# A change to a kernel

A Trainium2 kernel in raw Bass. Each change is traced through the code before it is run; then its result is given, and at the end why.

## The inputs

From the reference program:

~~~python
kernel_name = 'mk_sandwich_d1_jaxref_r2_320b6b'
_drawn_inputs = setup_inputs
def setup_inputs(seed: int=0):
    np.random.seed(seed)
    _w = jnp.asarray
    def _L0_attn_setup():
        import jax, jax.numpy as jnp
        import numpy as np
        D_MODEL = 512
        NUM_HEADS = 16
        HEAD_DIM = D_MODEL // NUM_HEADS
        ALPHA = 1.0
        key = jax.random.key(seed)
        ks = jax.random.split(key, 9)
        B, T, D = (2, 1024, D_MODEL)
        s = 1.0 / np.sqrt(D)
        inp = {'x': jax.random.normal(ks[0], (B, T, D), dtype=jnp.float32), 'Wq': jax.random.uniform(ks[1], (D, D), jnp.float32, -s, s), 'bq': jax.random.uniform(ks[2], (D,), jnp.float32, -s, s), 'Wk': jax.random.uniform(ks[3], (D, D), jnp.float32, -s, s), 'bk': jax.random.uniform(ks[4], (D,), jnp.float32, -s, s), 'Wv': jax.random.uniform(ks[5], (D, D), jnp.float32, -s, s), 'bv': jax.random.uniform(ks[6], (D,), jnp.float32, -s, s), 'Wo': jax.random.uniform(ks[7], (D, D), jnp.float32, -s, s), 'bo': jax.random.uniform(ks[8], (D,), jnp.float32, -s, s)}
        return inp
    _L0_attn_in = _L0_attn_setup()
    def _L0_ffn_setup():
        import jax, jax.numpy as jnp
        import numpy as np
        IN_FEATURES = 512
        ACT_BITS = 4
        def _hadamard(size: int) -> np.ndarray:
            h = np.array([[1.0]], dtype=np.float64)
            while h.shape[0] < size:
                h = np.block([[h, h], [h, -h]])
            return (h / np.sqrt(size)).astype(np.float32)
        def _quantize_activations(x, bits=ACT_BITS):
            pos = 2 ** (bits - 1) - 1
            neg = 2 ** (bits - 1)
            scale = jnp.clip(jnp.max(jnp.abs(jax.lax.stop_gradient(x)), axis=-1, keepdims=True), 1e-05) / pos
            q = jnp.clip(jnp.round(x / scale), -neg, pos) * scale
            return x + jax.lax.stop_gradient(q - x)
        def _ternary_quantize_ste(w):
            scale = jnp.clip(jnp.mean(jnp.abs(jax.lax.stop_gradient(w)), axis=1, keepdims=True), 1e-05)
            n = w / scale
            tern = jnp.where(n > 0.5, 1.0, jnp.where(n < -0.5, -1.0, 0.0))
            q = tern * scale
            return w + jax.lax.stop_gradient(q - w)
        key = jax.random.key(seed)
        k1, k2 = jax.random.split(key)
        x = jax.random.normal(k1, (8, 4096, IN_FEATURES), dtype=jnp.float32)
        bound = 1.0 / np.sqrt(IN_FEATURES)
        weight = jax.random.uniform(k2, (512, IN_FEATURES), dtype=jnp.float32, minval=-bound, maxval=bound)
        return {'x': x, 'weight': weight}
    _L0_ffn_in = _L0_ffn_setup()
    _d = {'L0_attn_x': _L0_attn_in['x'], 'L0_attn_Wq': _L0_attn_in['Wq'], 'L0_attn_bq': _L0_attn_in['bq'], 'L0_attn_Wk': _L0_attn_in['Wk'], 'L0_attn_bk': _L0_attn_in['bk'], 'L0_attn_Wv': _L0_attn_in['Wv'], 'L0_attn_bv': _L0_attn_in['bv'], 'L0_attn_Wo': _L0_attn_in['Wo'], 'L0_attn_bo': _L0_attn_in['bo'], 'L0_ffn_weight': _L0_ffn_in['weight']}
    _x0 = _d['L0_attn_x']
    _d['L0_attn_x'] = jax.random.normal(jax.random.fold_in(jax.random.key(seed), 1), (8, 1024, 512), dtype=_x0.dtype)
    del _x0
    return _d
def setup_inputs(seed=0):
    import zlib
    import numpy as np
    out = dict(_drawn_inputs(seed))
    spreads = {}
    factors = {}
    for name, (base, spread) in spreads.items():
        noise = np.random.default_rng([zlib.crc32(name.encode()), seed]).standard_normal(out[name].shape)
        drawn = base * np.exp(spread * noise) if base else spread * noise
        out[name] = jnp.asarray(drawn.astype(out[name].dtype))
    for name, factor in factors.items():
        out[name] = (out[name] * factor).astype(out[name].dtype)
    return out
~~~

## The kernel

This version passes the check below. Parts that the changes do not touch are left out, as marked.

~~~python
from contextlib import ExitStack
import concourse.bass as bass
from concourse import mybir
P = 128
B, T, D = 8, 1024, 512
NH, HD = 16, 32
TT = T // P
KC = D // P
HALF = T // 2
EPS = 1e-5
QMAX = 7.0
ROUND = 1.5 * 2.0 ** 23
SCALE = float(HD) ** -0.5
HAD = float(D) ** -0.5
LOW = -3.0e38
PRIME = 1
SX, SW = 2.0 ** 4, 2.0 ** 6
SQ = SX * SW
SS = SQ * SQ
RP = 3 * HD
# ... lines 21 to 25 left out
TP = 2
W2 = TP * P
# ... lines 28 to 34 stand in the diff
BACKW = 24
BW = BACKW + SUB
# ... lines 37 to 42 left out
AX_X = mybir.AxisListType.X
AX_XY = mybir.AxisListType.XY
def until(eng, sem, value):
    if value > 0:
        eng.wait_ge(sem, value)
def fast_path(nc, x, wqT, wkT, wvT, woT, bq, bk, bv, bo, wff, had16, identity, window, ident16,
              rows_const, headsel, out, flag_sb):
    with ExitStack() as ctx:
        def sb(name, shape, dt):
            return ctx.enter_context(nc.sbuf_tensor("f_" + name, shape, dt))
        def sem(name):
            return ctx.enter_context(nc.semaphore("f_" + name))
        def ps(name):
            return ctx.enter_context(nc.psum_tensor("f_" + name, [P, D], F32))
        ps_st = [ps("st0"), ps("st1")]
        ps_o = [ps("o0"), ps("o1")]
        ps_job = [ps(f"job{i}") for i in range(4)]
        def bank(kind, i=0):
            return ps_job[ORDER.index((kind, i)) % 4]
        W = {n: (sb(f"w{n}h", [P, KC, D], F16), sb(f"w{n}l", [P, KC, D], F16)) for n in "qkvo"}
        had = sb("had", [P, KC, D], F16)
        ternT = sb("ternT", [P, KC, D], BF16)
        xT = [(sb(f"xTh{i}", [P, KC, W2], F16), sb(f"xTl{i}", [P, KC, W2], F16)) for i in range(2)]
        OT = [(sb(f"OTh{i}", [P, KC, W2], F16), sb(f"OTl{i}", [P, KC, W2], F16)) for i in range(2)]
        stacks = [sb(f"stacks{i}", [P, 2, NH, W2], F16) for i in range(3)]
# ... lines 68 to 72 left out
        ident = sb("ident", [P, P], F32)
        identh = sb("identh", [P, P], F16)
        identb = sb("identb", [P, P], BF16)
        window_sb = sb("window", [P, 7 * BW], BF16)
        sel = sb("sel", [P, 4, P], BF16)
        ones = sb("ones", [P, HD], F32)
        bo_bc = sb("bo_bc", [P, D], F32)
        ffscale_bc = sb("ffscale_bc", [P, D], F32)
        bias = sb("bias", [P, 3, KC], F32)
# ... lines 82 to 96 left out
        guard = sb("guard", [P, 16], F32)
# ... lines 98 to 101 left out
        f_veps, f_rstd = col(4), col(6)
# ... lines 103 to 109 left out
        ffcol = small[:, 46:62].rearrange("p (a c) -> p a c", c=KC)
        minus_half = sb("minus_half", [P, TP], F32)
        round_col = sb("round_col", [P, 1], F32)
        fst = sb("fst", [P, TP, 6], F32)
# ... lines 114 to 124 stand in the diff
        xTh_made = sem("xTh_made")
        xTl_made = sem("xTl_made")
        f_veps_made = sem("f_veps_made")
        f_rstd_made = sem("f_rstd_made")
# ... lines 129 to 180 left out
        out_done = sem("out_done")
        guard_step = sem("guard_step")
        guard_spread = sem("guard_spread")
        wide = [t[:].bitcast(F32).rearrange("p m h n -> p (m h n)").rearrange("p (a c n) -> p a c n", a=2, n=D)
                for t in stacks]
        wstage = [wide[i // 2][:, i % 2] for i in range(4)]
        ffstage, fftmp = wide[2][:, 0], wide[2][:, 1]
# ... lines 188 to 197 stand in the diff
            return t[s // PER, s % PER * W2:(s % PER + 1) * W2, :].rearrange("(t p) n -> p t n", p=P)
        def parts(s):
            return ([(s, 0, 0, P, 2 * P)] + ([(s - 1, 1, 0, 0, P)] if s % PER else [])
                    + [(s, 1, 1, 3 * P, P)])
        @block.sync
        def _(sp):
# ... lines 204 to 226 stand in the diff
                for part, which in enumerate(((0, 2), (0, 3), (1, 2))):
                    pair = slice(which[0], which[1] + 1, which[1] - which[0])
                    for r in range(4):
                        sp.dma_start(stacks[n % 3][part * HD:(part + 1) * HD, :, 4 * r:4 * r + 4, :],
                                     stage[r * HD:(r + 1) * HD, pair, :, :]).then_inc(stacked, 16)
            def max_rows(s):
                sp.wait_ge(max_kept, s + 1)
                for part in range(2):
# ... lines 235 to 241 stand in the diff
                    until(sp, x1_made, TP * (s - 1))
                    sp.dma_start(xres[:], rows_of(x, s - 1)).then_inc(xres_in, 16)
                if has(s + 3) and s + 3 >= 2:
# ... lines 245 to 250 stand in the diff
            nc.gpsimd.memset(minus_half[:], -0.5).then_inc(pool_consts, 1)
# ... lines 252 to 258 stand in the diff
            def clear_future(s, g):
                pool.wait_ge(expd, NH * s + 4 * g + 4)
# ... lines 261 to 270 left out
            def finish_out(k):
                for t in range(TP):
                    pool.wait_ge(z_normed, TP * k + t + 1)
                    nc.gpsimd.tensor_tensor(z[:, t, :], z[:, t, :], x1[k % 2][:, t, :],
# ... lines 275 to 281 stand in the diff
                if has(n):
                    square_of(n, 0)
# ... lines 284 to 297 left out
                if has(k):
                    power(x_rstd, x_veps, x_veps_made, k + 1, x_rstd_made)
                if has(s):
                    clear_future(s, 3)
# ... lines 302 to 325 stand in the diff
                                     bank("x", t)[:].rearrange("p (c n) -> p c n", c=KC), ACT.Copy,
                                     scale=SX).then_inc(xTh_made, 1)
# ... lines 328 to 333 stand in the diff
                    nc.scalar.activation(stage[:, 2 * m, g, :], bank("qk", g)[:, m * W2:(m + 1) * W2], ACT.Identity,
                                         bias=bias[:, m, g:g + 1]).then_inc(qk_high, 1)
            def keep_v(n, t):
                act.wait_ge(v_product, TP * n + t + 1)
                until(act, pv_done, 4 * (n - 1))
                nc.scalar.activation(V[n % 3][:, t, :], bank("v", t)[:], ACT.Copy, scale=1.0 / SQ).then_inc(v_kept, 1)
            def keep_max(s):
                act.wait_ge(max_turned, s + 1)
                until(act, max_in, s * 32)
                nc.scalar.activation(mrow[:], bank("max")[0:4 * NH, 0:P // 2].bitcast(F16),
                                     ACT.Copy).then_inc(max_kept, 1)
            def exps(s, g, half):
                lo = 0 if s % PER else P
                for r in (2 * half, 2 * half + 1):
# ... lines 348 to 350 left out
                    nc.scalar.activation(PT[g % 2][:, r, lo:D], ps_st[r % 2][:, lo:D], ACT.Exp,
                                         scale=1.0 / SS).then_inc(expd, 1)
            def heads_high(s, g):
                act.wait_ge(o32_made, 4 * s + g + 1)
                nc.scalar.activation(OT[s % 2][0][:, g, :], o32[:, g % 2, :],
                                     ACT.Identity, bias=bias[:, 2, g:g + 1]).then_inc(OTh_made, 1)
            def x2_high(k, t):
                act.wait_ge(x2_turned, TP * k + t + 1)
                until(act, h_product, TP * k + t - 1)
                nc.scalar.activation(x2T[0][:, :, t * P:(t + 1) * P],
                                     bank("turn", t)[:].rearrange("p (c n) -> p c n", c=KC), ACT.Copy,
                                     scale=SX).then_inc(x2h_made, 1)
            def round_levels(k, t):
                act.wait_ge(qinv_made, TP * k + t + 1)
                nc.scalar.activation(y[:, t, :], bank("h", t)[:], ACT.Identity, bias=round_col[:],
                                     scale=qinv[:, t:t + 1]).then_inc(rounded, 1)
            def keep_q(k, t):
                act.wait_ge(q_turned, TP * k + t + 1)
                until(act, f_product, TP * k + t - 1)
                nc.scalar.activation(qT[:, :, t * P:(t + 1) * P],
                                     bank("q", t)[:, 0:D // 2].bitcast(BF16).rearrange("p (c n) -> p c n", c=KC),
                                     ACT.Copy).then_inc(qT_made, 1)
            def norm_z(k):
                act.wait_ge(z_cols, k + 1)
# ... lines 375 to 384 stand in the diff
                    keep_q(k - 1, 0)
                if has(n):
                    qk_high_part(n, 1)
                if has(k - 1):
# ... lines 389 to 400 stand in the diff
                if has(k - 1):
                    norm_z(k - 1)
# ... lines 403 to 409 left out
                if has(s):
# ... lines 411 to 416 stand in the diff
                    x2_high(k, 0)
# ... lines 418 to 427 left out
                if has(m):
                    front_high(m, 1)
                if has(k):
# ... lines 431 to 471 stand in the diff
            def note(ins):
                bsteps[0] += 1
                ins.then_inc(back_step, 1)
            def settled():
                dve.wait_ge(back_step, bsteps[0])
            def front_stats(m):
                dve.wait_ge(xin_in[m % 2], (m // 2 + 1) * 16)
                for t in range(TP):
                    fnote(nc.vector.bn_stats(fst[:, t, :], xin[m % 2][:, t, :]))
                until(dve, xn_made, TP * m)
                dve.wait_ge(front_step, fsteps[0])
                for t in range(TP):
                    fnote(nc.vector.bn_aggr(f_mv[:, t, :], fst[:, t, :]))
                dve.wait_ge(front_step, fsteps[0])
                nc.vector.tensor_scalar(f_veps, f_mv[:, :, 1], EPS, None, ALU.add).then_inc(f_veps_made, 1)
            def front_norm(m):
                dve.wait_ge(f_rstd_made, m + 1)
                for t in range(TP):
                    nc.vector.tensor_scalar(xin[m % 2][:, t, :], xin[m % 2][:, t, :], f_mv[:, t, 0:1],
                                            f_rstd[:, t:t + 1], ALU.subtract, ALU.mult).then_inc(xn_made, 1)
            def front_low(m, t):
                dve.wait_ge(xTh_made, TP * m + t + 1)
                cols = slice(t * P, (t + 1) * P)
                nc.vector.scalar_tensor_tensor(xT[m % 2][1][:, :, cols],
                                               bank("x", t)[:].rearrange("p (c n) -> p c n", c=KC), SX,
                                               xT[m % 2][0][:, :, cols], ALU.mult, ALU.subtract)\
                  .then_inc(xTl_made, 1)
            def qk_low_part(n, g):
# ... lines 500 to 502 left out
                for m in range(2):
                    nc.vector.scalar_tensor_tensor(stage[:, 2 * m + 1, g, :], bank("qk", g)[:, m * W2:(m + 1) * W2],
                                                   bias[:, m, g:g + 1], stage[:, 2 * m, g, :], ALU.add,
                                                   ALU.subtract).then_inc(qk_low, 1)
            def keep_norms(n):
                dve.wait_ge(norms_product, n + 1)
                nc.vector.tensor_reduce(nmax[:, n:n + 1], bank("norms")[:], AX_X, ALU.max).then_inc(norms_kept, 1)
            def maxima(n, i):
# ... lines 511 to 513 left out
                nc.vector.tensor_reduce(rmax[:, n % 2, 4 * i:4 * i + 4],
                                        bank("s", i)[:, 0:4 * BW].rearrange("q (i k) -> q i k", k=BW),
                                        AX_X, ALU.max).then_inc(max_found, 1)
            def split_max(n):
                dve.wait_ge(max_found, 8 * n + 8)
                nc.vector.tensor_reduce(mmin[:, n:n + 1], rmax[:, n % 2, :], AX_X, ALU.min).then_inc(min_found, 1)
# ... lines 520 to 526 left out
            def normalise(s, g):
                dve.wait_ge(pv_done, 4 * s + g + 1)
                until(dve, OTl_made, 4 * s + g - 1)
                nc.vector.reciprocal(o32[:, g % 2, :], ps_o[g % 2][:, W2:D]).then_inc(recip_made, 1)
# ... lines 531 to 538 left out
            def statistics(which, src, mv):
                for t in range(TP):
                    note(nc.vector.bn_stats(bst[:, which, t, :], src[:, t, :]))
                settled()
                for t in range(TP):
                    note(nc.vector.bn_aggr(mv[:, t, :], bst[:, which, t, :]))
# ... lines 545 to 550 stand in the diff
                dve.wait_ge(y_made, TP * k + TP)
# ... lines 552 to 564 left out
            def x2_norm(k):
                dve.wait_ge(x_rstd_made, k + 1)
                for t in range(TP):
                    nc.vector.tensor_scalar(y[:, t, :], x1[k % 2][:, t, :], x_mv[:, t, 0:1], x_rstd[:, t:t + 1],
                                            ALU.subtract, ALU.mult).then_inc(x2_made, 1)
            def x2_low(k, t):
                dve.wait_ge(x2h_made, TP * k + t + 1)
                nc.vector.scalar_tensor_tensor(x2T[1][:, :, t * P:(t + 1) * P],
                                               bank("turn", t)[:].rearrange("p (c n) -> p c n", c=KC), SX,
                                               x2T[0][:, :, t * P:(t + 1) * P], ALU.mult,
                                               ALU.subtract).then_inc(x2l_made, 1)
# ... lines 576 to 587 left out
            def level(k, t):
                dve.wait_ge(rounded, TP * k + t + 1)
                nc.vector.tensor_scalar(q16[:, t, :], y[:, t, :], ROUND, QMAX, ALU.subtract,
# ... lines 591 to 598 stand in the diff
                dve.wait_ge(z_made, TP * k + TP)
# ... lines 600 to 603 left out
            def z_columns(k):
                dve.wait_ge(z_rstd_made, k + 1)
                note(nc.vector.tensor_tensor(z_mul, z_rstd, qscale, ALU.mult))
                settled()
# ... lines 608 to 619 stand in the diff
                    front_stats(m)
# ... lines 621 to 624 left out
                if has(m):
                    front_norm(m)
                if has(n):
                    qk_low_part(n, 2)
                if has(k - 1):
# ... lines 630 to 635 stand in the diff
                if has(k):
# ... lines 637 to 683 left out
            def judged(ins):
                gs[0] += 1
                ins.then_inc(guard_step, 1)
                dve.wait_ge(guard_step, gs[0])
            dve.wait_ge(norms_kept, STEPS)
# ... lines 689 to 691 left out
            dve.wait_ge(min_found, STEPS)
# ... lines 693 to 702 left out
            judged(nc.vector.tensor_reduce(g1[:, 0:1], passed[:, 0:12], AX_X, ALU.min))
# ... lines 704 to 725 stand in the diff
                    for a, b in ((0, 0), (1, 0), (0, 1)):
                        mm = pe.matmul(dst, lhs[a](c), rhs[b](c), start=(n == 0), stop=(n == 3 * KC - 1))
# ... lines 728 to 736 left out
            def claim(kind, i, step):
# ... lines 738 to 740 left out
                for before in range(at - 4, -3 * len(ORDER), -4):
                    turn, slot = divmod(before, len(ORDER))
                    kind, i = ORDER[slot]
                    if has(turn + AHEAD[kind]):
                        pe.wait_ge(*emptied[kind](turn + AHEAD[kind], i))
                        break
            def front_tile(m, t):
                claim("x", t, m)
                pe.wait_ge(xn_made, TP * m + t + 1)
                for c in range(KC):
                    mm = pe.transpose(bank("x", t)[:, c * P:(c + 1) * P], xin[m % 2][:, t, c * P:(c + 1) * P],
                                      ident[:])
                mm.then_inc(front_turned, 1)
            def qk(n, g):
# ... lines 755 to 760 stand in the diff
                                       [lambda c, h=h: w[h][:, c, g * P:(g + 1) * P] for h in range(2)],
                                       [lambda c, h=h: xT[n % 2][h][:, c, :] for h in range(2)])
# ... lines 763 to 774 stand in the diff
            def scores(n, i):
# ... lines 776 to 779 left out
                dst = bank("s", i)
# ... lines 781 to 802 left out
            def keys(s, g, half):
                if g == 0 and half == 0:
# ... lines 805 to 810 stand in the diff
                    for js, J, I, at, w in parts(s):
                        mm = pe.matmul(ps_st[r % 2][:, at:at + w], Ks[js % 3][:, h, J * P:(J + 1) * P],
                                       Qs[s % 3][:, h, I * P:I * P + w], start=True, stop=True)
                    mm.then_inc(keyed, 1)
            def weigh(s, g):
                pe.wait_ge(masked, 4 * s + g + 1)
# ... lines 817 to 822 stand in the diff
                    for summing in range(2):
                        for r in range(4):
                            rows = slice(r * HD, (r + 1) * HD)
                            mm = pe.matmul(ps_o[g % 2][rows, summing * W2 + o:summing * W2 + o + w],
# ... lines 827 to 832 left out
            def out_product(k, t):
# ... lines 834 to 839 stand in the diff
                              [lambda c, h=h: W["o"][h][:, c, :] for h in range(2)]).then_inc(y_product, 1)
            def turn_x2(k, t):
                claim("turn", t, k)
# ... lines 843 to 854 left out
            def turn_q(k, t):
                claim("q", t, k)
                pe.wait_ge(q_made, TP * k + t + 1)
                for c in range(KC):
                    mm = pe.transpose(bank("q", t)[:, 0:D // 2].bitcast(BF16)[:, c * P:(c + 1) * P],
                                      q16[:, t, c * P:(c + 1) * P], identb[:])
# ... lines 861 to 872 stand in the diff
                if has(s):
# ... lines 874 to 900 left out
                if has(s):
                    keys(s, 2, 0)
                    weigh(s, 1)
                if has(n):
                    values(n, 0)
# ... lines 906 to 916 stand in the diff
                if has(s):
                    keys(s, 3, 1)
# ... lines 919 to 941 left out
def general_path(nc, x, wqT, wkT, wvT, woT, bq, bk, bv, bo, wff, hadamard, identity, decay, maskT, rank3, out):
    with ExitStack() as ctx:
        def sb(name, shape, dt):
            return ctx.enter_context(nc.sbuf_tensor("g_" + name, shape, dt))
        def sem(name):
            return ctx.enter_context(nc.semaphore("g_" + name))
        bank = ctx.enter_context(nc.psum_tensor("g_bank", [P, 2 * T], F32))
# ... lines 949 to 952 left out
        ident = sb("ident", [P, P], F32)
        identb = sb("identb", [P, P], BF16)
# ... lines 955 to 962 left out
        bo_bc = sb("bo_bc", [P, D], F32)
        ffscale_bc = sb("ffscale_bc", [P, D], F32)
        tern = sb("tern", [P, KC, D], BF16)
        ternT = sb("ternT", [P, KC, D], BF16)
        ffcol = sb("ffcol", [P, 4, KC], F32)
        X = sb("X", [P, TT, D], F32)
        Y = sb("Y", [P, TT, D], F32)
# ... lines 970 to 989 left out
        consts_in = sem("consts_in")
        ffw_in = sem("ffw_in")
        pool_consts = sem("pool_consts")
        identb_made = sem("identb_made")
        ff_sums = sem("ff_sums")
        ff_step = sem("ff_step")
        tern_turned = sem("tern_turned")
        tern_kept = sem("tern_kept")
        ffscale_spread = sem("ffscale_spread")
        ffscale_kept = sem("ffscale_kept")
        bqs_made = sem("bqs_made")
        x_in = sem("x_in")
        out_done = sem("out_done")
# ... lines 1003 to 1038 left out
        def _(sp):
            n = 0
            for name, src in (("q", wqT), ("k", wkT), ("v", wvT), ("o", woT)):
                sp.dma_start(w_sb[name][:], src.rearrange("(c p) n -> p c n", p=P)).then_inc(consts_in, 16)
            sp.dma_start(had[:], hadamard.rearrange("(c p) n -> p c n", p=P)).then_inc(consts_in, 16)
            sp.dma_start(ident[:], identity).then_inc(consts_in, 16)
            sp.dma_start(decay_sb[:], decay).then_inc(consts_in, 16)
            sp.dma_start(maskT_sb[:], maskT).then_inc(consts_in, 16)
            sp.dma_start(key_rows[:], rank3[0]).then_inc(consts_in, 16)
            sp.dma_start(query_rows[:], rank3[1]).then_inc(consts_in, 16)
            with nc.allow_non_contiguous_dma(reason="two bias columns of 2 KiB"):
                sp.dma_start(bqk[:, 0, :], bq.rearrange("(c p) -> p c", p=P)).then_inc(consts_in, 16)
                sp.dma_start(bqk[:, 1, :], bk.rearrange("(c p) -> p c", p=P)).then_inc(consts_in, 16)
            sp.dma_start(bv_bc[:], bv.partition_broadcast(P)).then_inc(consts_in, 16)
# ... lines 1053 to 1076 left out
        def _(act):
# ... lines 1078 to 1081 left out
            for c in range(KC):
                if c >= 2:
                    act.wait_ge(ff_sums, c - 1)
                nc.scalar.activation(PT[:, c % 2, 0:D], Y[:, c, :], ACT.Abs,
                                     accum_out=ffcol[:, 0, c:c + 1]).then_inc(ff_sums, 1)
# ... lines 1087 to 1400 left out
    window = np.where(at <= il % SUB, (at - il % SUB) * SS, LOW)
    window = np.tile(window, (1, 7))
# ... lines 1403 to 1406 left out
    K, S = 2.0 ** 15, 2.0 ** 5
# ... lines 1408 to 1419 left out
    rows_const = np.repeat(np.stack([query_rows, key_rows], axis=1)[:, :, None, :], NH, axis=2).astype(np.float16)
    headsel = np.zeros((P, 4, P))
    for i in range(4):
        headsel[np.arange(P), i, HD * i + np.arange(P) // HD] = 1.0
    identity = np.eye(P, dtype=np.float32)
# ... lines 1425 to 1460 left out
~~~

## The check

Each version is built for the chip and then run in the instruction-level simulator with its race detector on. The run must end, and the outputs must be finite and agree with the reference within bounds. A version can fail by a data race, a semaphore race, a deadlock, NaN or inf, wrong values, a read of memory that it has not written, or a refusal by the build. The simulator fills memory that was never written with NaN and refuses most reads of bytes that still belong to an earlier tile.

## Change 1, to the kernel above

~~~diff
--- before.py
+++ after.py
@@ -28,7 +28,7 @@
 STEPS = B * T // W2
 PER = T // W2
 ORDER = (("qk", 0), ("max", 0), ("q", 0), ("qk", 1), ("q", 1), ("qk", 2), ("f", 0), ("qk", 3), ("f", 1), ("y", 0),
-         ("y", 1), ("v", 0), ("s", 0), ("s", 1), ("v", 1), ("turn", 0), ("turn", 1), ("norms", 0), ("s", 2), ("s", 3),
+         ("y", 1), ("v", 0), ("v", 1), ("s", 0), ("s", 1), ("turn", 0), ("turn", 1), ("norms", 0), ("s", 2), ("s", 3),
          ("x", 0), ("h", 0), ("s", 4), ("s", 5), ("s", 6), ("s", 7), ("x", 1), ("h", 1))
 AHEAD = {"x": 2, "qk": 1, "v": 1, "norms": 1, "s": 1, "max": 0, "y": -1, "turn": -1, "h": -1, "q": -2, "f": -2}
 SUB = P // 2
@@ -114,11 +114,22 @@
         bst = sb("bst", [P, 3, TP, 6], F32)
         consts_in = sem("consts_in")
         rows_in = sem("rows_in")
-        w_in = sem("w_in")
+        w_in = [sem(f"w_in{i}") for i in range(4)]
+        ff_in = sem("ff_in")
+        ident_in = sem("ident_in")
+        bias_in = sem("bias_in")
+        bo_in = sem("bo_in")
         pool_consts = sem("pool_consts")
-        setup_act = sem("setup_act")
-        setup_dve = sem("setup_dve")
-        setup_pe = sem("setup_pe")
+        identb_made = sem("identb_made")
+        w_high = sem("w_high")
+        w_low = sem("w_low")
+        bias_step = sem("bias_step")
+        ff_abs = sem("ff_abs")
+        ff_step = sem("ff_step")
+        tern_turned = sem("tern_turned")
+        tern_kept = sem("tern_kept")
+        ffscale_spread = sem("ffscale_spread")
+        ffscale_kept = sem("ffscale_kept")
         xin_in = [sem(f"xin_in{i}") for i in range(2)]
         xn_made = sem("xn_made")
         front_turned = sem("front_turned")
@@ -188,10 +199,11 @@
         fftern = PT[0][:, 0:2, :].bitcast(BF16).rearrange("p a n -> p (a n)").rearrange("p (c n) -> p c n", n=D)
         WSCALE = {"q": SW * SCALE, "k": SW, "v": SW, "o": SW}
         whole_ones = y[:, 0, 0:P]
-        WLOADS, CLOADS = 4 + 1 + 4 + 1, 4
-        SETUP_DVE = 1 + 2 * 4 + 5 + 3 + 3 * KC
-        SETUP_ACT = 1 + 4 + KC + KC + 1
+        CLOADS = 4
+        FF_STEPS = 3 + 3 * KC
         block = ctx.enter_context(nc.Block())
+        def tern_bank(c):
+            return ps_st[c // 2][:, c % 2 * W2:(c % 2 + 1) * W2].bitcast(BF16)
         def has(s):
             return 0 <= s < STEPS
         def rows_of(t, s):
@@ -204,23 +216,31 @@
             def load_front(m):
                 until(sp, front_turned, TP * (m - 1))
                 sp.dma_start(xin[m % 2][:], rows_of(x, m)).then_inc(xin_in[m % 2], 16)
-            for i, src in enumerate((wqT, wkT, wvT, woT)):
-                sp.dma_start(wstage[i], src.rearrange("(c p) n -> p c n", p=P)).then_inc(w_in, 16)
-            sp.dma_start(ffstage, wff.rearrange("(c p) n -> p c n", p=P)).then_inc(w_in, 16)
-            with nc.allow_non_contiguous_dma(reason="bias columns of 2 KiB"):
-                for i, src in enumerate((bq, bk, bv)):
-                    sp.dma_start(bias[:, i, :], src.rearrange("(c p) -> p c", p=P)).then_inc(w_in, 16)
-                sp.dma_start(guard[:, 12:16], bo.rearrange("(c p) -> p c", p=P)).then_inc(w_in, 16)
-            sp.dma_start(ident[:], identity).then_inc(w_in, 16)
+            def load_weights(i, src):
+                sp.dma_start(wstage[i], src.rearrange("(c p) n -> p c n", p=P)).then_inc(w_in[i], 16)
+            def load_bias(dst, src):
+                with nc.allow_non_contiguous_dma(reason="bias columns of 2 KiB"):
+                    sp.dma_start(dst, src.rearrange("(c p) -> p c", p=P)).then_inc(bias_in, 16)
+            def load_rows(i):
+                sp.dma_start(stacks[i][RP:P], rows_const).then_inc(rows_in, 16)
             load_front(0)
+            sp.dma_start(ident[:], identity).then_inc(ident_in, 16)
+            load_weights(0, wqT)
+            load_weights(1, wkT)
+            load_bias(bias[:, 0, :], bq)
+            load_bias(bias[:, 1, :], bk)
+            load_weights(2, wvT)
+            load_weights(3, woT)
+            load_bias(bias[:, 2, :], bv)
+            load_bias(guard[:, 12:16], bo)
+            sp.dma_start(ffstage, wff.rearrange("(c p) n -> p c n", p=P)).then_inc(ff_in, 16)
+            load_front(1)
+            sp.dma_start(sel[:], headsel).then_inc(consts_in, 16)
+            sp.dma_start(window_sb[:], window).then_inc(consts_in, 16)
             sp.dma_start(identh[:], ident16).then_inc(consts_in, 16)
             sp.dma_start(had[:], had16.rearrange("(c p) n -> p c n", p=P)).then_inc(consts_in, 16)
-            sp.dma_start(window_sb[:], window).then_inc(consts_in, 16)
-            sp.dma_start(sel[:], headsel).then_inc(consts_in, 16)
-            load_front(1)
-            sp.wait_ge(setup_dve, SETUP_DVE)
-            for t in stacks:
-                sp.dma_start(t[RP:P], rows_const).then_inc(rows_in, 16)
+            sp.wait_ge(w_low, 2)
+            load_rows(0)
             def restack(n):
                 sp.wait_ge(qk_low, 8 * n + 8)
                 until(sp, keyed, NH * (n - 1))
@@ -235,7 +255,7 @@
                     sp.dma_start(
                         Qs[s % 3][RP + part:RP + part + 1, :, :].rearrange("q h (i l) -> q (h i) l", l=P),
                         mrow[part * 2 * NH:(part + 1) * 2 * NH, :]).then_inc(max_in, 16)
-            for s in range(-2, STEPS + 1):
+            for s in range(-1, STEPS + 1):
                 if has(s):
                     max_rows(s)
                 if has(s - 1):
@@ -245,6 +265,11 @@
                     load_front(s + 3)
                 if has(s + 1):
                     restack(s + 1)
+                if s == -1:
+                    sp.wait_ge(w_low, 4)
+                    load_rows(1)
+                    sp.wait_ge(ff_step, FF_STEPS)
+                    load_rows(2)
         @block.gpsimd
         def _(pool):
             nc.gpsimd.memset(ones[:], 1.0 / SQ).then_inc(pool_consts, 1)
@@ -252,7 +277,7 @@
             nc.gpsimd.memset(round_col[:], ROUND).then_inc(pool_consts, 1)
             nc.gpsimd.memset(whole_ones, 1.0).then_inc(pool_consts, 1)
             pool.wait_ge(pool_consts, 4)
-            pool.dma_start(bo_bc[:], bo.partition_broadcast(P)).then_inc(out_done, 16)
+            pool.dma_start(bo_bc[:], bo.partition_broadcast(P)).then_inc(bo_in, 16)
             def power(dst, src, made, value, done):
                 pool.wait_ge(made, value)
                 nc.gpsimd.tensor_tensor(dst, src, minus_half[:], ALU.pow).then_inc(done, 1)
@@ -275,7 +300,8 @@
                                             ALU.add).then_inc(out_made, 1)
                 pool.wait_ge(out_made, TP * k + TP)
                 pool.dma_start(rows_of(out, k), z[:]).then_inc(out_done, 16)
-            for s in range(-2, STEPS + 2):
+            power(f_rstd, f_veps, f_veps_made, 1, f_rstd_made)
+            for s in range(-1, STEPS + 2):
                 n, m, k = s + 1, s + 2, s - 1
                 if has(m):
                     power(f_rstd, f_veps, f_veps_made, m + 1, f_rstd_made)
@@ -302,24 +328,25 @@
             pool.wait_ge(guard_step, 4)
             nc.gpsimd.partition_all_reduce(guard2[:], guard[:], P, bass.bass_isa.ReduceOp.max)\
               .then_inc(guard_spread, 1)
-            pool.wait_ge(out_done, 16 * (STEPS + 1))
+            pool.wait_ge(out_done, 16 * STEPS)
         @block.scalar
         def _(act):
-            act.wait_ge(w_in, 16 * WLOADS)
-            nc.scalar.activation(identb[:], ident[:], ACT.Copy).then_inc(setup_act, 1)
-            for i, n in enumerate("qkvo"):
-                nc.scalar.activation(W[n][0][:], wstage[i], ACT.Copy, scale=WSCALE[n]).then_inc(setup_act, 1)
-            for c in range(KC):
-                nc.scalar.activation(fftmp[:, c, :], ffstage[:, c, :], ACT.Abs,
-                                     accum_out=ffcol[:, 0, c:c + 1]).then_inc(setup_act, 1)
-            for c in range(KC):
-                act.wait_ge(setup_pe, c + 1)
-                bank_c = ps_job[c]
-                nc.scalar.activation(ternT[:, c, :], bank_c[:, 0:D // 2].bitcast(BF16),
-                                     ACT.Copy).then_inc(setup_act, 1)
-            act.wait_ge(setup_pe, KC + 1)
-            nc.scalar.activation(ffscale_bc[:], ps_o[0][:], ACT.Copy).then_inc(setup_act, 1)
-            act.wait_ge(setup_dve, SETUP_DVE)
+            act.wait_ge(pool_consts, 4)
+            def weights_high(i):
+                act.wait_ge(w_in[i], 16)
+                n = "qkvo"[i]
+                nc.scalar.activation(W[n][0][:], wstage[i], ACT.Copy, scale=WSCALE[n]).then_inc(w_high, 1)
+            def sum_ff():
+                act.wait_ge(ff_in, 16)
+                for c in range(KC):
+                    nc.scalar.activation(fftmp[:, c, :], ffstage[:, c, :], ACT.Abs,
+                                         accum_out=ffcol[:, 0, c:c + 1]).then_inc(ff_abs, 1)
+            def keep_tern():
+                act.wait_ge(tern_turned, KC)
+                for c in range(KC):
+                    nc.scalar.activation(ternT[:, c, :], tern_bank(c), ACT.Copy).then_inc(tern_kept, 1)
+                act.wait_ge(ffscale_spread, 1)
+                nc.scalar.activation(ffscale_bc[:], ps_o[0][:], ACT.Copy).then_inc(ffscale_kept, 1)
             def front_high(m, t):
                 act.wait_ge(front_turned, TP * m + t + 1)
                 nc.scalar.activation(xT[m % 2][0][:, :, t * P:(t + 1) * P],
@@ -328,6 +355,8 @@
             def qk_high_part(n, g):
                 act.wait_ge(qk_product, 4 * n + g + 1)
                 if g == 0:
+                    if n == 0:
+                        act.wait_ge(bias_step, 4)
                     until(act, stacked, n * (16 * 12))
                     until(act, squared, n * 4)
                 for m in range(2):
@@ -375,10 +404,18 @@
                 for t in range(TP):
                     nc.scalar.activation(z[:, t, :], z[:, t, :], ACT.Identity, bias=z_off[:, t:t + 1],
                                          scale=z_mul[:, t:t + 1]).then_inc(z_normed, 1)
-            for s in range(-2, STEPS + 2):
+            act.wait_ge(ident_in, 16)
+            nc.scalar.activation(identb[:], ident[:], ACT.Copy).then_inc(identb_made, 1)
+            weights_high(0)
+            front_high(0, 0)
+            front_high(0, 1)
+            weights_high(1)
+            for s in range(-1, STEPS + 2):
                 n, m, k = s + 1, s + 2, s - 1
                 if has(n):
                     qk_high_part(n, 0)
+                if s == -1:
+                    weights_high(2)
                 if has(s):
                     keep_max(s)
                 if has(k - 1):
@@ -389,12 +426,16 @@
                     keep_q(k - 1, 1)
                 if has(k):
                     heads_high(k, 3)
+                if s == -1:
+                    weights_high(3)
                 if has(n):
                     qk_high_part(n, 2)
                 if has(s):
                     exps(s, 0, 0)
                 if has(n):
                     qk_high_part(n, 3)
+                if s == -1:
+                    sum_ff()
                 if has(s):
                     exps(s, 0, 1)
                     exps(s, 1, 0)
@@ -411,6 +452,8 @@
                     exps(s, 2, 1)
                 if has(n):
                     keep_v(n, 1)
+                if s == -1:
+                    keep_tern()
                 if has(s):
                     exps(s, 3, 0)
                 if has(k):
@@ -431,41 +474,50 @@
                     round_levels(k, 1)
         @block.vector
         def _(dve):
-            made = [0]
-            def setup(ins):
-                made[0] += 1
-                ins.then_inc(setup_dve, 1)
-                dve.wait_ge(setup_dve, made[0])
-            dve.wait_ge(w_in, 16 * WLOADS)
-            dve.wait_ge(consts_in, 16 * CLOADS)
-            dve.wait_ge(out_done, 16)
-            setup(nc.vector.memset(guard[:, 4:8], 0.0))
-            for i, n in enumerate("qkvo"):
-                setup(nc.vector.tensor_reduce(guard[:, i:i + 1], wstage[i], AX_XY, ALU.max,
-                                              apply_absolute_value=True))
-                dve.wait_ge(setup_act, 2 + i)
-                setup(nc.vector.scalar_tensor_tensor(W[n][1][:], wstage[i], WSCALE[n], W[n][0][:],
-                                                     ALU.mult, ALU.subtract))
-            setup(nc.vector.tensor_reduce(guard[:, 4:5], bias[:], AX_XY, ALU.max, apply_absolute_value=True))
-            setup(nc.vector.tensor_reduce(guard[:, 5:6], guard[:, 12:16], AX_X, ALU.max,
-                                          apply_absolute_value=True))
-            setup(nc.vector.memset(guard[:, 9:16], 0.0))
-            setup(nc.vector.tensor_scalar(bias[:, 0, :], bias[:, 0, :], SQ * SCALE, None, ALU.mult))
-            setup(nc.vector.tensor_scalar(bias[:, 1:3, :], bias[:, 1:3, :], SQ, None, ALU.mult))
-            dve.wait_ge(setup_act, 1 + 4 + KC)
-            setup(nc.vector.tensor_scalar(ffcol[:, 1, :], ffcol[:, 0, :], 1.0 / D, 1e-5, ALU.mult, ALU.max))
-            setup(nc.vector.tensor_scalar(ffcol[:, 2, :], ffcol[:, 1, :], 0.5, None, ALU.mult))
-            setup(nc.vector.tensor_scalar(ffcol[:, 3, :], ffcol[:, 1, :], -0.5, None, ALU.mult))
-            for c in range(KC):
-                setup(nc.vector.tensor_scalar(fftmp[:, c, :], ffstage[:, c, :], ffcol[:, 3, c:c + 1], None,
-                                              ALU.is_lt))
-                setup(nc.vector.scalar_tensor_tensor(fftern[:, c, :], ffstage[:, c, :], ffcol[:, 2, c:c + 1],
-                                                     fftmp[:, c, :], ALU.is_gt, ALU.subtract))
-            for c in range(KC):
-                setup(nc.vector.tensor_scalar(z[:, 0, c * P:(c + 1) * P], ident[:], ffcol[:, 1, c:c + 1],
-                                              None, ALU.mult))
-            assert made[0] == SETUP_DVE, made[0]
             fsteps, bsteps = [0], [0]
+            def weights_low(i):
+                dve.wait_ge(w_high, i + 1)
+                n = "qkvo"[i]
+                nc.vector.scalar_tensor_tensor(W[n][1][:], wstage[i], WSCALE[n], W[n][0][:],
+                                               ALU.mult, ALU.subtract).then_inc(w_low, 1)
+            def scale_bias():
+                dve.wait_ge(bias_in, 16 * 4)
+                nc.vector.tensor_reduce(guard[:, 4:5], bias[:], AX_XY, ALU.max,
+                                        apply_absolute_value=True).then_inc(bias_step, 1)
+                nc.vector.tensor_reduce(guard[:, 5:6], guard[:, 12:16], AX_X, ALU.max,
+                                        apply_absolute_value=True).then_inc(bias_step, 1)
+                dve.wait_ge(bias_step, 2)
+                nc.vector.tensor_scalar(bias[:, 0, :], bias[:, 0, :], SQ * SCALE, None, ALU.mult).then_inc(bias_step, 1)
+                nc.vector.tensor_scalar(bias[:, 1:3, :], bias[:, 1:3, :], SQ, None, ALU.mult).then_inc(bias_step, 1)
+            def weight_guards():
+                dve.wait_ge(bias_step, 4)
+                nc.vector.memset(guard[:, 6:16], 0.0).then_inc(bias_step, 1)
+                for i, n in enumerate("qkvo"):
+                    nc.vector.tensor_reduce(guard[:, i:i + 1], W[n][0][:], AX_XY, ALU.max,
+                                            apply_absolute_value=True).then_inc(bias_step, 1)
+                dve.wait_ge(bias_step, 9)
+                for i, n in enumerate("qkvo"):
+                    nc.vector.tensor_scalar(guard[:, i:i + 1], guard[:, i:i + 1], 1.0 / WSCALE[n], None,
+                                            ALU.mult).then_inc(bias_step, 1)
+            def ternary():
+                made = [0]
+                def step(ins):
+                    made[0] += 1
+                    ins.then_inc(ff_step, 1)
+                    dve.wait_ge(ff_step, made[0])
+                dve.wait_ge(ff_abs, KC)
+                step(nc.vector.tensor_scalar(ffcol[:, 1, :], ffcol[:, 0, :], 1.0 / D, 1e-5, ALU.mult, ALU.max))
+                step(nc.vector.tensor_scalar(ffcol[:, 2, :], ffcol[:, 1, :], 0.5, None, ALU.mult))
+                step(nc.vector.tensor_scalar(ffcol[:, 3, :], ffcol[:, 1, :], -0.5, None, ALU.mult))
+                for c in range(KC):
+                    step(nc.vector.tensor_scalar(fftmp[:, c, :], ffstage[:, c, :], ffcol[:, 3, c:c + 1], None,
+                                                 ALU.is_lt))
+                    step(nc.vector.scalar_tensor_tensor(fftern[:, c, :], ffstage[:, c, :], ffcol[:, 2, c:c + 1],
+                                                        fftmp[:, c, :], ALU.is_gt, ALU.subtract))
+                for c in range(KC):
+                    step(nc.vector.tensor_scalar(z[:, 0, c * P:(c + 1) * P], ident[:], ffcol[:, 1, c:c + 1],
+                                                 None, ALU.mult))
+                assert made[0] == FF_STEPS, made[0]
             def fnote(ins):
                 fsteps[0] += 1
                 ins.then_inc(front_step, 1)
@@ -545,6 +597,8 @@
                 settled()
             def y_out(k, t):
                 dve.wait_ge(y_product, TP * k + t + 1)
+                if k == 0 and t == 0:
+                    dve.wait_ge(bo_in, 16)
                 nc.vector.scalar_tensor_tensor(y[:, t, :], bank("y", t)[:], 1.0 / (SQ * SW), bo_bc[:],
                                                ALU.mult, ALU.add).then_inc(y_made, 1)
             def y_stats(k):
@@ -591,8 +645,10 @@
                                         ALU.min).then_inc(q_made, 1)
             def scale_out(k, t):
                 dve.wait_ge(f_product, TP * k + t + 1)
+                if k == 0 and t == 0:
+                    dve.wait_ge(ffscale_kept, 1)
                 if t == 0:
-                    dve.wait_ge(out_done, 16 * k + 16)
+                    until(dve, out_done, 16 * k)
                 nc.vector.tensor_tensor(z[:, t, :], bank("f", t)[:], ffscale_bc[:], ALU.mult).then_inc(z_made, 1)
             def z_stats(k):
                 note(nc.vector.tensor_tensor(qscale2, qscale, qscale, ALU.mult))
@@ -608,12 +664,21 @@
                 note(nc.vector.tensor_tensor(z_off, z_mv[:, :, 0], z_mul, ALU.mult))
                 settled()
                 nc.vector.tensor_tensor(z_off, y_off, z_off, ALU.subtract).then_inc(z_cols, 1)
-            for s in range(-2, STEPS + 2):
+            front_stats(0)
+            front_norm(0)
+            front_low(0, 0)
+            front_low(0, 1)
+            weights_low(0)
+            weights_low(1)
+            scale_bias()
+            for s in range(-1, STEPS + 2):
                 n, m, k = s + 1, s + 2, s - 1
                 if has(k - 1):
                     level(k - 1, 1)
                 if has(n):
                     qk_low_part(n, 0)
+                if s == -1:
+                    weights_low(2)
                 if has(k):
                     normalise(k, 3)
                 if has(m):
@@ -630,6 +695,11 @@
                     scale_out(k - 1, 0)
                 if has(n):
                     qk_low_part(n, 3)
+                if s == -1:
+                    weights_low(3)
+                    ternary()
+                if s == 0:
+                    weight_guards()
                 if has(k - 1):
                     scale_out(k - 1, 1)
                     z_stats(k - 1)
@@ -704,22 +774,20 @@
             judged(nc.vector.tensor_scalar(flag_sb[:], g1[:, 0:1], -1.0, 1.0, ALU.mult, ALU.add))
         @block.tensor
         def _(pe):
-            pe.wait_ge(consts_in, 16 * CLOADS)
             pe.wait_ge(pool_consts, 4)
-            pe.wait_ge(setup_act, 1)
-            for kc in range(KC):
-                bank_c = ps_job[kc]
+            pe.wait_ge(ident_in, 16)
+            def turn_tern():
+                for kc in range(KC):
+                    for c in range(KC):
+                        pe.wait_ge(ff_step, 3 + 2 * (c + 1))
+                        mm = pe.transpose(tern_bank(kc)[:, c * P:(c + 1) * P],
+                                          fftern[:, c, kc * P:(kc + 1) * P], identb[:])
+                    mm.then_inc(tern_turned, 1)
+                pe.wait_ge(ff_step, FF_STEPS)
                 for c in range(KC):
-                    pe.wait_ge(setup_dve, SETUP_DVE - 12 + 2 * (c + 1))
-                    mm = pe.transpose(bank_c[:, 0:D // 2].bitcast(BF16)[:, c * P:(c + 1) * P],
-                                      fftern[:, c, kc * P:(kc + 1) * P], identb[:])
-                mm.then_inc(setup_pe, 1)
-            pe.wait_ge(setup_dve, SETUP_DVE)
-            for c in range(KC):
-                mm = pe.matmul(ps_o[0][:, c * P:(c + 1) * P], whole_ones, z[:, 0, c * P:(c + 1) * P],
-                               start=True, stop=True)
-            mm.then_inc(setup_pe, 1)
-            pe.wait_ge(setup_act, SETUP_ACT)
+                    mm = pe.matmul(ps_o[0][:, c * P:(c + 1) * P], whole_ones, z[:, 0, c * P:(c + 1) * P],
+                                   start=True, stop=True)
+                mm.then_inc(ffscale_spread, 1)
             def split_product(dst, lhs, rhs):
                 n = 0
                 for c in range(KC):
@@ -755,6 +823,8 @@
                 claim("qk", g, n)
                 if g == 0:
                     pe.wait_ge(xTl_made, TP * (n + 1))
+                    if n == 0:
+                        pe.wait_ge(w_low, 2)
                 for m in range(2):
                     w = W["qk"[m]]
                     mm = split_product(bank("qk", g)[:, m * W2:(m + 1) * W2],
@@ -763,12 +833,16 @@
                 mm.then_inc(qk_product, 1)
             def values(n, t):
                 claim("v", t, n)
+                if n == 0 and t == 0:
+                    pe.wait_ge(w_low, 3)
                 split_product(bank("v", t)[:],
                               [lambda c, h=h: xT[n % 2][h][:, c, t * P:(t + 1) * P] for h in range(2)],
                               [lambda c, h=h: W["v"][h][:, c, :] for h in range(2)]).then_inc(v_product, 1)
             def norms(n):
                 claim("norms", 0, n)
                 pe.wait_ge(squared, 4 * n + 4)
+                if n == 0:
+                    pe.wait_ge(consts_in, 16 * CLOADS)
                 for i in range(4):
                     mm = pe.matmul(bank("norms")[:], sel[:, i, :], square[:, i, :], start=(i == 0), stop=(i == 3))
                 mm.then_inc(norms_product, 1)
@@ -805,6 +879,7 @@
                     pe.wait_ge(max_in, (s + 1) * 32)
                     if s == 0:
                         pe.wait_ge(rows_in, 16 * 3)
+                        pe.wait_ge(tern_kept, KC)
                 for r in (2 * half, 2 * half + 1):
                     h = 4 * r + g
                     until(pe, expd, NH * s + 4 * g + r - 1)
@@ -817,6 +892,8 @@
                 until(pe, o32_made, 4 * s + g - 1)
                 if g == 0:
                     pe.wait_ge(v_kept, TP * s + TP)
+                    if s == 0:
+                        pe.wait_ge(ffscale_kept, 1)
                 blocks = parts(s)
                 for n, (js, J, I, at, w) in enumerate(blocks):
                     o = I * P
@@ -834,6 +911,8 @@
                 claim("y", t, k)
                 if t == 0:
                     pe.wait_ge(OTl_made, 4 * k + 4)
+                    if k == 0:
+                        pe.wait_ge(w_low, 4)
                 tile = slice(t * P, (t + 1) * P)
                 split_product(bank("y", t)[:],
                               [lambda c, h=h: OT[k % 2][h][:, c, tile] for h in range(2)],
@@ -861,12 +940,16 @@
                 mm.then_inc(q_turned, 1)
             def second(k, t):
                 claim("f", t, k)
+                if k == 0 and t == 0:
+                    pe.wait_ge(tern_kept, KC)
                 pe.wait_ge(qT_made, TP * k + t + 1)
                 for c in range(KC):
                     mm = pe.matmul(bank("f", t)[:], qT[:, c, t * P:(t + 1) * P], ternT[:, c, :],
                                    start=(c == 0), stop=(c == KC - 1))
                 mm.then_inc(f_product, 1)
-            for s in range(-2, STEPS + 2):
+            front_tile(0, 0)
+            front_tile(0, 1)
+            for s in range(-1, STEPS + 2):
                 n, m, k = s + 1, s + 2, s - 1
                 if has(n):
                     qk(n, 0)
@@ -906,11 +989,15 @@
                 if has(s):
                     keys(s, 2, 1)
                 if has(n):
+                    values(n, 1)
+                if s == -1:
+                    turn_tern()
+                if has(s):
+                    keys(s, 3, 0)
+                if has(n):
                     scores(n, 0)
                     scores(n, 1)
-                    values(n, 1)
-                if has(s):
-                    keys(s, 3, 0)
+                if has(s):
                     weigh(s, 2)
                 if has(k):
                     turn_x2(k, 0)
~~~

### Trace

1. Hunks in order.
- ORDER: ("v",1) moves to index 12, ("s",0) and ("s",1) to 13 and 14; job banks change.
- Semaphores: `w_in` splits into four; the `setup_*` semaphores give way to `ff_in`, `ident_in`, `bias_in`, `bo_in`, `identb_made`, `w_high`, `w_low`, `bias_step`, `ff_abs`, `ff_step`, `tern_turned`, `tern_kept`, `ffscale_spread`, `ffscale_kept`.
- `FF_STEPS` = 15; `tern_bank(c)` lies in `ps_st`.
- Sync: loads reordered; `load_rows(0)` after `w_low` 2; loop from -1; rows 1 and 2 loaded at s == -1.
- Pool: `bo_bc` counts on `bo_in`; one `power` before the loop; final `out_done` is 16·STEPS.
- Scalar: setup split into `weights_high`, `sum_ff`, `keep_tern`; `identb` copy increments `identb_made`.
- Vector: `weights_low`, `scale_bias`, `weight_guards`, `ternary`; new waits in `y_out` and `scale_out`.
- Tensor: `turn_tern`, new first-trip waits, `values(n, 1)` ahead of `scores`.

2. ORDER and banks. v0 is index 11 (bank 3), v1 12 (bank 0), s0 13 (bank 1), s1 14 (bank 2), turn0 15 (bank 3). The tensor loop issues values 0, values 1, scores 0, scores 1, turn_x2 0, matching ORDER. `claim` steps back by 4: v1 waits on ("f",1), s0 on ("y",0), s1 on ("y",1), ("turn",1) on v1, norms on s0. `emptied` and most of the vector loop order are left out, so a cycle there cannot be traced.

3. Staging inside `stacks`. `wstage[0]` and `[1]` are `stacks[0]`, `[2]` and `[3]` are `stacks[1]`, `ffstage` and `fftmp` are `stacks[2]`.
- `load_rows(0)` follows `sp.wait_ge(w_low, 2)`; each `weights_low(i)` waited on `w_high` i+1, so both readers are done.
- `restack(0)` writes `stacks[0]` later on the same queue, after that wait.
- `load_rows(1)` follows `w_low` 4, `load_rows(2)` follows `ff_step` 15, whose first step waited `ff_abs` 4.
- `restack(1)` (s=0) and `restack(2)` (s=1) are issued after those waits. All three overwrites are closed.

4. Does `scores(0, 0)` at s=-1 see `rows_in`? Its waits stand in lines left out. `keys` waits `rows_in` 48. Both later row loads depend only on vector work at s=-1, so such a wait can be met.

5. DMA semaphores. `w_in[i]`, `ff_in`, `ident_in`, `bo_in` carry one DMA each. `bias_in` is waited at the full 64 and `consts_in` at the full 64. `out_done` now counts stores only: `scale_out(1, 0)` waits 16, k=31 waits 496, the pool ends at 512 = 16·32. For k=0 `z` is overwritten after `ffscale_kept` 1, which follows `ffscale_spread`, the matmuls that read `z[:, 0]`.

6. Constants on the tensor engine. `sel` is first read in `norms(0)`, after `consts_in` 64. `identh` is read from s=0 on and `had` from s=1 on. By ORDER norms (17) comes after s0 and s1 (13, 14), so `scores(0, 0)` and `scores(0, 1)` run before that wait. Whether `scores` or `maxima` read `window_sb` stands in lines 776–802 and 511–513, left out; this stays open.

7. Deadlock at s=-1.
- Vector prelude: `front_stats(0)` → pool `power` → `front_norm(0)` → `front_tile(0, t)` → `front_high` → `front_low`. Scalar does `weights_high(0)`, both `front_high`, `weights_high(1)` in an order that needs only DMAs and `front_turned`.
- `qk(0, 0)` waits `xTl_made` 2 and `w_low` 2; `qk_high_part(0, 0)` waits `bias_step` 4, reached in `scale_bias`.
- `weights_low(2)` needs `weights_high(2)`, directly after `qk_high_part(0, 0)`. `values(0, 0)` waits `w_low` 3.
- `sum_ff` follows `qk_high_part(0, 3)`; `ternary` follows `qk_low_part(0, 3)` and `weights_low(3)`; `turn_tern` waits `ff_step` 5 to 15; `keep_tern` waits `tern_turned` 4. No printed cycle.

8. `tern_bank`. c=0,1 are the halves of `ps_st[0]`, c=2,3 of `ps_st[1]`; 256 fp32 columns are 512 bf16, matching `ternT[:, c, :]`. Runs are 128 elements, even and 4-byte aligned. `keep_tern` waits for all four groups before any read, so no transpose overlaps a scalar read of the bank. `keys(0, 0, 0)` overwrites `ps_st` after `tern_kept` 4; `weigh(0, 0)` overwrites `ps_o[0]` after `ffscale_kept` 1. `fftern` is `PT[0]`; the first `exps` follows `keep_tern` on the scalar queue, past `tern_turned` 4.

9. `identb`. Written by `nc.scalar.activation(identb[:], ident[:], ACT.Copy).then_inc(identb_made, 1)`; read by the transposes in `turn_tern`. The old `pe.wait_ge(setup_act, 1)` is gone, and no printed line waits on `identb_made`. Is the read ordered otherwise? `turn_tern` waits `ff_step` ≥ 5, whose steps follow `dve.wait_ge(ff_abs, KC)`. `ff_abs` is incremented on completion of scalar activations issued many instructions after the copy. Earlier still, `qk(0, 0)` waited `w_low` 2, which followed `w_high` from the activation directly after the copy. The Trainium skill, "PSUM — Partial Sum Buffer", states that the scalar queue is strict FIFO and that an increment attached to an engine instruction fires on its completion. It does not say that a later instruction's completion proves an earlier one's write landed. The chain is indirect; between the copy and `ff_abs` the scalar queue also blocks on `qk_product`, which depends on its own later activations finishing. The question is narrowed, not closed by a direct wait.

10. `ident` on the vector engine. `ternary` reads it without `ident_in`; the scalar engine waited `ident_in` 16 before everything, and `ff_abs` carries that order. The tensor engine waits directly.

11. `guard`.
- `scale_bias` reads `guard[:, 12:16]`; the memset of 6:16 follows `bias_step` 4.
- Columns 4 and 5 are written by reduces, 0–3 by `weight_guards`, 6–15 by the memset, so all 16 are written.
- `W[n][0]` reads follow `w_high` 4, waited in `weights_low(3)`. The rescale follows `bias_step` 9 = 4+1+4.
- The final increments reach 13, and no printed line waits on 13. The readers are `partition_all_reduce` after `guard_step` 4 and the `judged` lines, some thirty trips later, behind many same-engine waits on later vector instructions. The Trainium skill, "VectorE: DVE Perf Modes", states that one intervening vector operation removes the stale same-engine read.
- Column 8 is newly zeroed at s=0; its other writer is left out.
- The guard now measures fp16-rounded weights divided by the scale, a relative change near 2⁻¹¹.

12. Remaining first reads. `bias[:, 2]` in `heads_high` follows `bias_step` 4 on the scalar queue. `bo_bc` follows `bo_in` 16, `ffscale_bc` follows `ffscale_kept` 1, `W["o"]` follows `w_low` 4. `whole_ones` in `y` is overwritten by `y_out(0, 0)` after `y_product`, issued after the spread matmuls, which complete in program order. `round_col` follows `act.wait_ge(pool_consts, 4)`. Eleven net new semaphores, plus three more for `w_in`, is small against the 256 on the core, of which some are reserved.

13. Forecast. No printed line yields a certain fault. The riskiest new access is the `identb` read in `turn_tern`, held by `dve.wait_ge(ff_abs, KC)` and `pe.wait_ge(ff_step, ...)` through the scalar FIFO. Next is a possible early read of `window_sb` before `consts_in`, whose lines are left out. Either would show as a data race. On the printed lines the version is expected to pass.

Verdict before the run: it passes the check (chance of passing: 57 in 100).

### Result

The version passed the check. It also gave the right result on a Trainium2 chip.

## Why change 1 passed

A near version failed with a data race:

~~~text
PsumBankConflict: PSUM bank conflict (core 0): Activation READ(f_st0) and the earlier PE WRITE(f_st0) both use PSUM bank 0, partitions 0-31, and nothing orders them: the earlier instruction is PE instruction #136 and engine Activation is only synchronized with PE instructions through #132.
Prior Instruction I-9989 :  PE Matmult wait:S[f_ff_step]>=11 out=[dt.bfloat16@f_st0_set+896:[[1024, 128], [1, 128]]] in=[dt.bfloat16@f_identb_set:[[128, 128], [1, 128]], dt.bfloat16@f_PT0_set+1664:[[4096, 128], [1, 128]]] start_tensor_calc=True stop_tensor_calc=True is_transpose=True tile_size=(128, 128) tile_position=(0, 0)  update:S[f_tern_turned]++1
[cut]
~~~

From that version to this one:

~~~diff
--- before.py
+++ after.py
@@ -343,6 +343,6 @@
                                          accum_out=ffcol[:, 0, c:c + 1]).then_inc(ff_abs, 1)
             def keep_tern():
+                act.wait_ge(tern_turned, KC)
                 for c in range(KC):
-                    act.wait_ge(tern_turned, c + 1)
                     nc.scalar.activation(ternT[:, c, :], tern_bank(c), ACT.Copy).then_inc(tern_kept, 1)
                 act.wait_ge(ffscale_spread, 1)
~~~

The change moves the ternary transposes from four separate `ps_job` banks into `tern_bank(c)`, which is `ps_st[c // 2][:, c % 2 * W2:(c % 2 + 1) * W2]`. Groups 0 and 1 now share `ps_st[0]`, groups 2 and 3 share `ps_st[1]`. `act.wait_ge(tern_turned, KC)` ahead of the loop in `keep_tern` holds every scalar read until all four groups have completed.

The near version waited `tern_turned` c + 1 inside the loop, as the old code did with `setup_pe`, where one bank per group protected it. There the copy of group 0 is ordered after group 0 only. The message shows the scalar engine synchronized through PE #132 and the conflicting write at #136, four later. That write waits `f_ff_step>=11`, which is 3 + 2·4, and increments `f_tern_turned`: the last transpose of a group in `f_st0`, and its output offset 896 = 512 + 3·128 makes it group 1, set against the read of group 0.

The rule is in the Trainium skill, "PSUM — Partial Sum Buffer": two engines on one bank and quadrant collide even at disjoint columns, so the guard goes by bank. The message applies it. The near version on a chip: not run.

Later reuse is closed by `pe.wait_ge(tern_kept, KC)` in `keys` and `pe.wait_ge(ffscale_kept, 1)` in `weigh`.

The trace in hindsight. The forecast was right. Step 8 decided it: "`keep_tern` waits for all four groups before any read", although step 13 ranked the `identb` read as riskier.

The count in step 12 holds: 14 new semaphores against 3 removed gives 11, and the split of `w_in` adds 3.

The race detector's pass settles, for the checker, step 9 (`identb` through `ff_abs` and `ff_step`), step 6 (`window_sb`) and step 11 (`guard`). Steps 2, 4, 6, 7 and 11 rested on left-out lines.

To carry over. When a change packs several PSUM results into halves of one bank, check that the reader waits for every write to that bank that does not itself wait for the read, not only for the write of its own columns. A per-group wait carried over from a one-bank-per-group layout no longer suffices.
